# A change to a kernel

A Trainium2 kernel in raw Bass. Each change is traced through the code before it is run; then its result is given, and at the end why.

## The inputs

From the reference program:

~~~python
kernel_name = 'mk_vit_tower_cls_d1_tok_img256_r4_ca5121'
~~~

The reference program's inputs, by name, type and shape:

~~~text
x: float32 [128, 64, 64, 3]
cls_tok: float32 [1, 1, 64]
L0_tok_fc0_w: float32 [3, 32]
L0_tok_fc0_b: float32 [32]
L0_tok_sw0: float32 [32, 32, 20, 20]
L0_tok_cw0: float32 [32, 32]
L0_tok_cb0: float32 [32]
L0_tok_sw1: float32 [32, 32, 20, 20]
L0_tok_cw1: float32 [32, 32]
L0_tok_cb1: float32 [32]
L0_tok_sw2: float32 [32, 32, 20, 20]
L0_tok_cw2: float32 [32, 32]
L0_tok_cb2: float32 [32]
L0_tok_sw3: float32 [32, 32, 20, 20]
L0_tok_cw3: float32 [32, 32]
L0_tok_cb3: float32 [32]
L0_tok_fc1_w: float32 [32, 64]
L0_tok_fc1_b: float32 [64]
L0_tok_fc2_w: float32 [64, 1]
L0_tok_fc2_b: float32 [1]
L0_attn_in_w: float32 [64, 64]
L0_attn_in_b: float32 [64]
L0_attn_ln_g: float32 [64]
L0_attn_ln_b: float32 [64]
L0_attn_inproj_w: float32 [256, 64]
L0_attn_conv_w: float32 [128, 4]
L0_attn_conv_b: float32 [128]
L0_attn_xproj_w: float32 [48, 128]
L0_attn_dtproj_w: float32 [128, 16]
L0_attn_dtproj_b: float32 [128]
L0_attn_A_log: float32 [128, 16]
L0_attn_Dp: float32 [128]
L0_attn_outproj_w: float32 [64, 128]
L0_attn_out_w: float32 [64, 64]
L0_attn_out_b: float32 [64]
L0_attn_oln_g: float32 [64]
L0_attn_oln_b: float32 [64]
L0_ffn_gate_w: float32 [64, 16]
L0_ffn_gate_b: float32 [16]
L0_ffn_w1: float32 [16, 64, 128]
L0_ffn_b1: float32 [16, 128]
L0_ffn_w2: float32 [16, 128, 64]
L0_ffn_b2: float32 [16, 64]
L0_ffn_gamma: float32 [64]
L0_ffn_beta: float32 [64]
~~~

## The kernel

This version passes the check below. Parts that the changes do not touch are left out, as marked.

~~~python
import numpy as np
from contextlib import ExitStack
import concourse.bass as bass
from concourse import mybir
F32 = mybir.dt.float32
ACT = mybir.ActivationFunctionType
ALU = mybir.AluOpType
P = 128
B, H, W, CH, CIN = 128, 64, 64, 32, 3
M = 20
KR = 2 * M
CHUNK = 16
GI = 4
NG = CHUNK // GI
NCHUNK = B // CHUNK
LAYERS = 4
NB = 8
BC = 512
J = 4
KG = M // J
GX = NB * BC
DFT_N = 96
MIX_N = 96
MIX_K = 5
SK = M * 2 * CHUNK
FC1 = 64
def dft_constants():
    k, n = np.arange(M), np.arange(H)
    ang = 2 * np.pi * np.outer(n, k) / H
    cos, sin = np.cos(ang), np.sin(ang)
    fwd_w = np.zeros((P, DFT_N))
    fwd_re, fwd_im = np.zeros((P, DFT_N)), np.zeros((P, DFT_N))
    inv_h = np.zeros((P, P))
    inv_w = np.zeros((P, P))
    a = np.where(k == 0, 1.0, 2.0)
    for b in range(2):
        n0, k0 = 64 * b, KR * b
        fwd_w[n0:n0 + 64, k0:k0 + M] = cos / 8
        fwd_w[n0:n0 + 64, k0 + M:k0 + KR] = -sin / 8
        fwd_re[n0:n0 + 64, k0:k0 + KR:2] = cos / 8
        fwd_re[n0:n0 + 64, k0 + 1:k0 + KR:2] = -sin / 8
        fwd_im[n0:n0 + 64, k0:k0 + KR:2] = sin / 8
        fwd_im[n0:n0 + 64, k0 + 1:k0 + KR:2] = cos / 8
        inv_h[k0:k0 + KR:2, n0:n0 + 64] = cos.T / 8
        inv_h[k0 + 1:k0 + KR:2, n0:n0 + 64] = -sin.T / 8
        inv_w[k0:k0 + M, n0:n0 + 64] = (a * cos / 8).T
        inv_w[k0 + M:k0 + KR, n0:n0 + 64] = (-a * sin / 8).T
    return np.concatenate([fwd_w, fwd_re, fwd_im, inv_h, inv_w, np.eye(P)], 1).astype(np.float32)
def fno_program(nc, t, nchunk=NCHUNK):
    ctx = ExitStack()
    with ctx:
        def sb(name, shape):
            return ctx.enter_context(nc.sbuf_tensor(name, shape, F32))
        def sem(name):
            return ctx.enter_context(nc.semaphore(name))
        consts = sb("dft_consts", [P, 3 * DFT_N + 3 * P])
        fwd_w = consts[:, 0:DFT_N]
        fwd_h = [consts[:, DFT_N:2 * DFT_N], consts[:, 2 * DFT_N:3 * DFT_N]]
        inv_h = consts[:, 3 * DFT_N:3 * DFT_N + P]
        inv_w = consts[:, 3 * DFT_N + P:3 * DFT_N + 2 * P]
        ident = consts[:, 3 * DFT_N + 2 * P:3 * DFT_N + 3 * P]
        fc0_rhs = sb("fc0_rhs", [P, CH * 16])
        pw_rhs = sb("pw_rhs", [P, LAYERS, CH * J])
        dc_bias = sb("dc_bias", [CH, LAYERS, 2 * CHUNK])
# ... lines 65 to 68 left out
        fc2_bias = sb("fc2_bias", [P, 1])
        coords = sb("coords", [P, 2, NB * P])
        mix_w = sb("mix_w", [P, KG * M, P])
        S = sb("S", [P, 2, KG, CHUNK, M, 2])
        D = sb("D", [P, CH, 2 * KR])
        V = sb("V", [P, P, CH])
        x_T = sb("x_T", [P, CH, P])
        x_X = sb("x_X", [P, NG, GX])
        Y = sb("Y", [P, 2 * KR, CH])
        y_flat = Y[:, :, :].rearrange("p k c -> p (k c)")
        rows_out = y_flat[:, 0:NG * BC].rearrange("p (g n) -> p g n", g=NG)
        N_G1 = 8
        g1 = x_T[:, :, :].rearrange("p c n -> p (c n)").rearrange("p (a n) -> p a n", a=N_G1)
        ev = [ctx.enter_context(nc.psum_tensor(f"ev{i}", [P, BC], F32)) for i in range(4)]
        ga = [ctx.enter_context(nc.psum_tensor(f"ga{i}", [P, BC], F32)) for i in range(3)]
        fc2_ps = ctx.enter_context(nc.psum_tensor("fc2_ps", [P, BC], F32))
        N_EV, N_GA = len(ev), len(ga)
        cleared = sem("cleared")
        const_in = sem("const_in")
        bias_ready = sem("bias_ready")
        coords_in = [sem(f"coords_in{i}") for i in range(2)]
        mixw_in = sem("mixw_in")
        ev_ready = sem("ev_ready")
        ev_taken = sem("ev_taken")
        ga_ready = sem("ga_ready")
        ga_taken = sem("ga_taken")
        g1_used = sem("g1_used")
        rows_ready = sem("rows_ready")
        stored = sem("stored")
        TURN_D, INV_T, TURN_X, FWD_W, FWD_H, MIX_T = 5, 8, 8, 8, 2, KG * M // MIX_K
        TURN_V = TURN_S = TURN_X // 2
        EV_FIRST = NG * (TURN_V + FWD_W + FWD_H)
        EV_MID = MIX_T + NG * (TURN_D + INV_T + TURN_V + FWD_W + FWD_H)
        EV_LAST = MIX_T + NG * (TURN_D + INV_T + TURN_V)
        EV_CHUNK = EV_FIRST + (LAYERS - 1) * EV_MID + EV_LAST
        GA_MID = NG * (NB + TURN_S)
        G1_T = 16
        GA_LAST = NG * (NB + TURN_S + G1_T)
        GA_CHUNK = LAYERS * GA_MID + GA_LAST
        def phases(eng, run):
            def chunk_phases(chunk):
                ev_c, ga_c = chunk * EV_CHUNK, chunk * GA_CHUNK
                run("first", chunk, ev_c, ga_c, None)
                with eng.Fori(0, LAYERS - 1) as layer:
                    run("mid", chunk, ev_c + layer * EV_MID + EV_FIRST, ga_c + layer * GA_MID + GA_MID, layer)
                run("last", chunk, ev_c + (EV_FIRST + (LAYERS - 1) * EV_MID), ga_c + LAYERS * GA_MID, LAYERS - 1)
            with eng.Fori(0, nchunk) as chunk:
                chunk_phases(chunk)
        zeroed = [fc0_rhs[:, :], pw_rhs[:, :, :].rearrange("p a b -> p (a b)"),
                  fc2_lhs[:, :, :].rearrange("p a b -> p (a b)"),
                  mix_w[:, :, :].rearrange("p a b -> p (a b)"), D[:, :, :].rearrange("p a b -> p (a b)"),
                  V[:, :, :].rearrange("p a b -> p (a b)"),
# ... lines 121 to 123 left out
        def _(pool):
            for tile in zeroed:
                pool.memset(tile, 0.0).then_inc(cleared, 1)
            pool.memset(coords[:, :, :].rearrange("p a b -> p (a b)"), 1.0).then_inc(cleared, 1)
        once = [(consts[:, :], t["dft"])]
        for h in range(16):
# ... lines 130 to 132 left out
        for l in range(LAYERS):
            for q in range(J):
                once.append((pw_rhs[CH * q:CH * q + CH, l, CH * q:CH * q + CH], t["cw"][l]))
# ... lines 136 to 144 left out
        def _(sp):
            sp.wait_ge(cleared, len(zeroed) + 1)
            sp.nop().then_inc(stored, 16)
            def load_coords(chunk, g):
                sp.dma_start(coords[0:48, g % 2, :], t["coords"][bass.ds(chunk * NG + g, 1), :, :]
                             .rearrange("a p n -> (a p) n")).then_inc(coords_in[g % 2], 16)
            def load_mix(l):
                for j in range(J):
                    sp.dma_start(mix_w[CH * j:CH * j + CH, :, CH * j:CH * j + CH], t["sw"][l * J + j])\
                        .then_inc(mixw_in, 16)
            for g in range(2):
                load_coords(0, g)
            with nc.allow_non_contiguous_dma(reason="small weights, once"):
                for dst, src in once:
                    sp.dma_start(dst, src).then_inc(const_in, 16)
            load_mix(0)
            def chunk_loads(chunk, more):
                for g in range(2, NG):
                    sp.wait_ge(ga_taken, chunk * GA_CHUNK + (g - 2) * (NB + TURN_S) + NB + 1)
                    load_coords(chunk, g)
                if more:
                    for g in range(2):
                        sp.wait_ge(ga_taken, chunk * GA_CHUNK + (g + 2) * (NB + TURN_S) + NB + 1)
                        load_coords(chunk + 1, g)
                for l in range(1, LAYERS):
                    sp.wait_ge(ev_taken, chunk * EV_CHUNK + EV_FIRST + (l - 1) * EV_MID + MIX_T + 1)
                    load_mix(l)
                if more:
                    sp.wait_ge(ev_taken, chunk * EV_CHUNK + EV_FIRST + (LAYERS - 1) * EV_MID + MIX_T + 1)
                    load_mix(0)
                for g in range(NG):
                    sp.wait_ge(rows_ready, chunk * NG + g + 2)
                    rows = t["maps"][bass.ds(chunk * NG + g, 1), :, :].rearrange("a p n -> (a p n)")
                    rows = rows.rearrange("(b i q j w) -> j i q b w", b=2, i=NB, q=4, j=J)
                    for q in range(J):
                        sp.dma_start(rows[q], rows_out[CH * q:CH * q + NB, g, :]
                                     .rearrange("i (q b w) -> i q b w", q=4, b=2)).then_inc(stored, 16)
            if nchunk > 1:
                with sp.Fori(0, nchunk - 1) as chunk:
                    chunk_loads(chunk, True)
            chunk_loads(nchunk - 1, False)
            sp.wait_ge(stored, 16 * J * nchunk * NG + 16)
        @block.tensor
        def _(pe):
            pe.nop().then_inc(g1_used, 1)
            pe.nop().then_inc(g1_used, 1)
            pe.wait_ge(const_in, 16 * len(once))
            pe.wait_ge(bias_ready, 1)
            def run(kind, chunk, ev0, ga0, layer):
                n = {"ev": 0, "ga": 0}
                def ev_tile():
                    i = n["ev"]
                    pe.wait_ge(ev_taken, ev0 + max(i - N_EV + 1, 0) + 1)
                    n["ev"] += 1
                    return ev[i % N_EV]
                def ga_tile():
                    i = n["ga"]
                    pe.wait_ge(ga_taken, ga0 + max(i - N_GA + 1, 0) + 1)
                    n["ga"] += 1
                    return ga[i % N_GA]
                def mix():
                    if kind == "last":
                        pe.wait_ge(mixw_in, (chunk * LAYERS + LAYERS) * (16 * J))
                    else:
                        pe.wait_ge(mixw_in, (chunk * LAYERS + layer + 1) * (16 * J))
                    for i in range(MIX_T):
                        ps = ev_tile()
                        kg, k0 = i // (M // MIX_K), i % (M // MIX_K) * MIX_K
                        for k in range(MIX_K):
                            k1 = min(k0 + k, M - MIX_N // (2 * CHUNK))
                            out = ps[:, MIX_N * k:MIX_N * k + MIX_N]
                            dc = i == 0 and k == 0
                            last = pe.matmul(out, mix_w[:, kg * M + k0 + k, :],
                                             S[:, 0, kg, :, k1:k1 + MIX_N // (2 * CHUNK), :]
                                             .rearrange("p b k r -> p k b r"),
                                             start=True, stop=not dc)
                            if dc:
                                last = pe.matmul(out[:, 0:2 * CHUNK], ident[0:CH, :], dc_bias[:, bass.ds(layer, 1), :]
                                                 .rearrange("p a b -> p (a b)"), start=False, stop=True)
                        last.then_inc(ev_ready, 1)
                def turn_d(g):
                    for i in range(TURN_D):
                        ps = ev_tile()
                        for s in range(4):
                            u = 4 * i + s
                            b_hi, r, kg = u // (2 * KG), (u // KG) % 2, u % KG
                            b0 = g * GI + 2 * b_hi
                            rows = S[:, r, kg, b0:b0 + 2, :, :].rearrange("p b k r -> p (b k r)")
                            last = pe.transpose(ps[0:2 * KR, P * s:P * s + P], rows, ident)
                        last.then_inc(ev_ready, 1)
                def inverse_h(d_at):
                    pe.wait_ge(ev_taken, ev0 + d_at + 1)
                    for i in range(INV_T):
                        ps = ev_tile()
                        for s in range(4):
                            last = pe.matmul(ps[0:2 * KR, P * s:P * s + P], D[:, 4 * i + s, :], inv_h,
                                             start=True, stop=True)
                        last.then_inc(ev_ready, 1)
                    return n["ev"]
                def project_coords(g):
                    pe.wait_ge(coords_in[g % 2], (chunk * (NG // 2) + g // 2 + 1) * 16)
                    for i in range(NB):
                        ps = ga_tile()
                        pe.matmul(ps[:, :], coords[:, g % 2, P * i:P * i + P], fc0_rhs[:, :],
                                  start=True, stop=True).then_inc(ga_ready, 1)
                def inverse_w_and_pointwise(g, v_at):
                    pe.wait_ge(ev_taken, ev0 + v_at + 1)
                    for i in range(NB):
                        ps = ga_tile()
                        v = V[:, 16 * i:16 * i + 16, :].rearrange("p n c -> p (n c)")
                        pe.matmul(ps[:, :], inv_w, v, start=True, stop=False)
                        for q in range(4):
                            col = (4 * i + q) * P
                            last = pe.matmul(ps[:, P * q:P * q + P], x_X[:, g, col:col + P],
                                             pw_rhs[:, bass.ds(layer, 1), :].rearrange("p a n -> p (a n)"),
                                             start=False, stop=q == 3)
                        last.then_inc(ga_ready, 1)
                def turn_x(g):
                    written = n["ga"] - NB
                    for i in range(TURN_X):
                        pe.wait_ge(ga_taken, ga0 + written + i + 2)
                        ps = ga_tile() if i % 2 else ev_tile()
                        for q in range(4):
                            col = (4 * i + q) * P
                            last = pe.transpose(ps[:, P * q:P * q + P], x_X[:, g, col:col + P], ident)
                        last.then_inc(ga_ready if i % 2 else ev_ready, 1)
                    return n["ev"]
                def forward_w():
                    for i in range(FWD_W):
                        ps = ev_tile()
                        for s in range(4):
                            c = 4 * i + s
                            last = pe.matmul(ps[:, DFT_N * s:DFT_N * s + DFT_N],
                                             x_T[:, c, :], fwd_w, start=True, stop=True)
                        last.then_inc(ev_ready, 1)
                    return n["ev"]
                def forward_h(y_at):
                    pe.wait_ge(ev_taken, ev0 + y_at + 1)
                    for b_hi in range(FWD_H):
                        ps = ev_tile()
                        for kg in range(KG):
                            for r in range(2):
                                k0 = KR * b_hi + M * r + J * kg
                                last = pe.matmul(ps[:, DFT_N * kg:DFT_N * kg + DFT_N],
                                                 Y[:, k0:k0 + J, :].rearrange("p j c -> p (j c)"), fwd_h[r],
                                                 start=r == 0, stop=r == 1)
                        last.then_inc(ev_ready, 1)
                def head(g, x_at):
                    ga_base = n["ga"]
                    def fc2(i):
                        pe.wait_ge(ga_taken, ga0 + ga_base + J * i + J + 1)
                        if i == 0:
                            pe.wait_ge(rows_ready, chunk * NG + g + 1)
                        for q in range(J):
                            last = pe.matmul(fc2_ps[CH * q:CH * q + CH, :], fc2_lhs[:, i, :],
                                             g1[:, (J * i + q) % N_G1, :], start=i == 0, stop=i == NB // 2 - 1)
                        last.then_inc(g1_used, 1)
                    for i in range(NB // 2):
                        pe.wait_ge(ev_taken, ev0 + x_at - TURN_V + i + 2)
                        pe.wait_ge(ga_taken, ga0 + ga_base - TURN_S + i + 2)
                        for q in range(J):
                            ps = ga_tile()
                            r = CH * q
                            for half in range(2):
                                col = BC * (2 * i + half)
                                last = pe.matmul(ps[FC1 * half:FC1 * half + FC1, :], fc1_w[r:r + CH, :],
                                                 x_X[r:r + CH, g, col:col + BC], start=True, stop=True)
                            last.then_inc(ga_ready, 1)
                        if i >= 1:
                            fc2(i - 1)
                    fc2(NB // 2 - 1)
# ... lines 316 to 341 left out
        def _(dve):
# ... lines 343 to 349 left out
            def run(kind, chunk, ev0, ga0, layer):
                n = {"ev": 0}
                def ev_tile():
                    i = n["ev"]
                    dve.wait_ge(ev_ready, ev0 + i + 1)
                    n["ev"] += 1
                    return ev[i % N_EV]
                def take(dst, src):
                    dve.tensor_copy(dst, src).then_inc(ev_taken, 1)
                def mix():
                    for i in range(MIX_T):
                        ps = ev_tile()
                        kg, k0 = i // (M // MIX_K), i % (M // MIX_K) * MIX_K
                        z = ps[:, 0:MIX_K * MIX_N].rearrange("p (k n b r) -> p k n b r", k=MIX_K, r=2, b=CHUNK)
                        s = S[:, :, kg, :, k0:k0 + MIX_K, :].rearrange("p s b k r -> p s k b r")
                        own = [min(k0 + k, M - MIX_N // (2 * CHUNK)) for k in range(MIX_K)]
                        own = [k0 + k - own[k] for k in range(MIX_K)]
                        runs = [(0, MIX_K, 0)] if own[-1] == 0 else \
                            [(0, MIX_K - 2, 0), (MIX_K - 2, MIX_K - 1, 1), (MIX_K - 1, MIX_K, 2)]
                        for a, e, n_own in runs:
                            zz, ss = z[:, a:e, n_own], s[:, :, a:e]
                            dve.tensor_scalar(ss[:, 1, :, :, 1], zz[:, :, :, 0], -1.0, None, ALU.mult)
                            dve.tensor_copy(ss[:, 1, :, :, 0], zz[:, :, :, 1])
                            ins = dve.tensor_copy(ss[:, 0], zz)
                        ins.then_inc(ev_taken, 1)
                def turn_d():
                    for i in range(TURN_D):
                        take(D[0:2 * KR, :, 16 * i:16 * i + 16],
                             ev_tile()[0:2 * KR, :].rearrange("p (k c) -> p c k", c=CH))
                def inverse_h():
                    for i in range(INV_T):
                        take(V[0:2 * KR, :, 4 * i:4 * i + 4], ev_tile()[0:2 * KR, :].rearrange("p (c n) -> p n c", n=P))
                def turn_x(g):
                    for i in range(0, TURN_X, 2):
                        take(x_X[:, g, BC * i:BC * i + BC], ev_tile()[:, :])
                def forward_w():
                    for i in range(FWD_W):
                        ps = ev_tile()
                        take(Y[:, :, 4 * i:4 * i + 4],
                             ps[:, 0:4 * DFT_N].rearrange("p (c k) -> p k c", k=DFT_N)[:, 0:2 * KR, :])
                def forward_h(g):
                    for b_hi in range(FWD_H):
                        ps = ev_tile()
                        b0 = g * GI + 2 * b_hi
                        take(S[:, 0, :, b0:b0 + 2, :, :].rearrange("p g b k r -> p g (b k r)"),
                             ps[:, 0:KG * DFT_N].rearrange("p (g n) -> p g n", n=DFT_N)[:, :, 0:2 * KR])
                def maps(g):
                    dve.wait_ge(g1_used, chunk * (NG * J) + J * (g + 1) + 2)
                    dve.tensor_scalar(rows_out[:, g, :], fc2_ps[:, :], fc2_bias[:, :], None, ALU.add)\
                        .then_inc(rows_ready, 1)
                if kind != "first":
# ... lines 401 to 420 left out
        def _(act):
            act.wait_ge(const_in, 16 * len(once))
            act.nop().then_inc(ga_taken, 1)
            def run(kind, chunk, ev0, ga0, layer):
                n = 0
                for g in range(NG):
                    for i in range(NB):
                        act.wait_ge(ga_ready, ga0 + n + 1)
                        f = ACT.Copy if kind == "first" else ACT.Gelu
                        x_new = act.activation(x_X[:, g, BC * i:BC * i + BC], ga[n % N_GA][:, :], f)
                        if kind != "last":
                            x_new = act.activation(x_T[:, :, 16 * i:16 * i + 16],
                                                   ga[n % N_GA][:, :].rearrange("p (n c) -> p c n", c=CH), f)
                        x_new.then_inc(ga_taken, 1)
                        n += 1
                    for i in range(1, TURN_X, 2):
                        act.wait_ge(ga_ready, ga0 + n + 1)
                        act.activation(x_X[:, g, BC * i:BC * i + BC], ga[n % N_GA][:, :], ACT.Copy)\
                            .then_inc(ga_taken, 1)
                        n += 1
                    if kind == "last":
                        for m in range(G1_T):
                            act.wait_ge(ga_ready, ga0 + n + 1)
                            act.wait_ge(g1_used, chunk * (NG * J) + J * g + m // J + 1)
                            act.activation(g1[:, m % N_G1, :], ga[n % N_GA][:, :], ACT.Gelu, bias=fc1_bias[:, :])\
                                .then_inc(ga_taken, 1)
                            n += 1
            phases(act, run)
DM, DI, DS, DTR, DC, WS = 64, 128, 16, 16, 4, 32
SEQ = H + 1
BLK = 2048
NBLK = B * H // BLK
TAIL = B
NTOK = B * SEQ
SUB = 1024
NE, FF = 16, 128
EPS = 1e-5
BF16 = mybir.dt.bfloat16
U32 = mybir.dt.uint32
def token_program(nc, t):
    ctx = ExitStack()
    with ctx:
        def sb(name, shape, dt=F32):
            return ctx.enter_context(nc.sbuf_tensor(name, shape, dt))
        padded = []
        def wide(name, cols):
            tile = sb(name, [P, cols])
            padded.append(tile[:, :])
            return tile, tile[0:DM, :]
        table = {}
        def sem(name, per_block=0):
            table[name] = (ctx.enter_context(nc.semaphore(name)), per_block)
            return name
# ... lines 474 to 482 left out
        def column(name, n, src):
            return load(name, [n, 1], src.rearrange("(p a) -> p a", a=1))
        ident = load("t_ident", [P, P], t["dft"][:, 3 * DFT_N + 2 * P:3 * DFT_N + 3 * P])
# ... lines 486 to 498 left out
        A = load("A", [DI, DS], t["A_log"])
# ... lines 500 to 514 left out
        h0_all, h0 = wide("h0", BLK)
# ... lines 516 to 541 left out
        psA = ctx.enter_context(nc.psum_tensor("psA", [P, BLK], F32))
        psB = ctx.enter_context(nc.psum_tensor("psB", [P, BLK], F32))
        N_ZERO = 5 + len(padded)
        NSUB = BLK // SUB
        NS_ALL = NSUB * DS
        NTL = BLK // BC
        weights_in, zeroed = sem("weights_in"), sem("zeroed")
# ... lines 549 to 590 left out
        CHAIN = 34
# ... lines 592 to 598 left out
        def stand_alone(eng):
            eng.nop().then_inc(S_(wait_passed), 1)
# ... lines 601 to 615 left out
        def S_(name):
            return table[name][0]
        def cut(w):
            return [(c, min(BC, w - c)) for c in range(0, w, BC)]
# ... lines 620 to 626 left out
        def _(pool):
            pool.nop().then_inc(S_(raw_free), 1)
            pool.memset(eps[:, :], EPS).then_inc(S_(zeroed), 1)
            for d in decay:
                pool.memset(d[:, :], 0.0).then_inc(S_(zeroed), 1)
            pool.memset(parts[:, :], 0.0).then_inc(S_(zeroed), 1)
            for tile in padded:
                pool.memset(tile, 0.0).then_inc(S_(zeroed), 1)
            pool.memset(sel[:, :, :].rearrange("p a b -> p (a b)"), 0.0).then_inc(S_(zeroed), 1)
        @block.sync
        def _(sp):
            sp.wait_ge(S_(zeroed), N_ZERO)
            with nc.allow_non_contiguous_dma(reason="small weights, once"):
                for dst, src in loads:
                    sp.dma_start(dst[tuple(slice(None) for _ in dst.shape)], src).then_inc(S_(weights_in), 16)
                sp.dma_start(gate_b[:, :], t["gate_b"].rearrange("(a e) -> a e", a=1).to_broadcast([P, NE]))\
                    .then_inc(S_(weights_in), 16)
            sp.nop().then_inc(S_(stored), 16)
            gpb = B // GI // NBLK
            def body(blk, w, win):
                if w == BLK:
                    sp.wait_ge(S_(raw_free), blk + 1)
                    src = t["maps"][bass.ds(blk * gpb, gpb), :, :].rearrange("g p n -> (g p n)")
                    sp.dma_start(raw[:, :, :], src.rearrange("(j n w) -> n j w", n=P, w=W)).then_inc(S_(maps_in), 16)
                sp.wait_ge(S_(out_ready), blk + 2)
                sp.dma_start(t["out"][:, bass.ds(blk * BLK, w)], nrm[:, 0:w]).then_inc(S_(stored), 16)
            blocks(sp, body)
            sp.wait_ge(S_(stored), 16 * (NBLK + 2))
# ... lines 655 to 957 left out
def lay_out(x):
# ... lines 959 to 961 left out
    sw = np.stack([f[f"L0_tok_sw{i}"] for i in range(LAYERS)])
    sw = sw.reshape(LAYERS, CH, CH, M, KG, J).transpose(0, 5, 1, 4, 3, 2).reshape(LAYERS * J, CH, KG * M, CH)
    out = {
# ... lines 965 to 971 left out
        "iota": np.tile(np.arange(NE, dtype=np.float32), (P, 1)),
# ... lines 973 to 984 left out
def declare(nc, arrays):
    return {k: nc.dram_tensor(f"in_{k}", v.shape, mybir.dt.from_np(v.dtype), kind="ExternalInput").ap()
            for k, v in arrays.items()}
def kernel(**inputs):
# ... lines 989 to 993 left out
    t["maps"] = nc.dram_tensor("maps", (B // GI, P, P), F32).ap()
    t["out"] = nc.dram_tensor("out", (DM, NTOK), F32, kind="ExternalOutput").ap()
# ... lines 996 to 1004 left out
~~~

## The check

Each version is built for the chip and then run in the instruction-level simulator with its race detector on. The run must end, and the outputs must be finite and agree with the reference within bounds. A version can fail by a data race, a semaphore race, a deadlock, NaN or inf, wrong values, a read of memory that it has not written, or a refusal by the build. The simulator fills memory that was never written with NaN and refuses most reads of bytes that still belong to an earlier tile.

## Change 1, to the kernel above

~~~diff
--- before.py
+++ after.py
@@ -20,10 +20,11 @@
 KG = M // J
 GX = NB * BC
 DFT_N = 96
-MIX_N = 96
-MIX_K = 5
-SK = M * 2 * CHUNK
+MIX_N = 2 * CHUNK
+MIX_K = M // 2
+FWD_C = [(0, 12), (12, 24), (24, CH)]
 FC1 = 64
+HALF = 64
 def dft_constants():
     k, n = np.arange(M), np.arange(H)
     ang = 2 * np.pi * np.outer(n, k) / H
@@ -56,20 +57,21 @@
         consts = sb("dft_consts", [P, 3 * DFT_N + 3 * P])
         fwd_w = consts[:, 0:DFT_N]
         fwd_h = [consts[:, DFT_N:2 * DFT_N], consts[:, 2 * DFT_N:3 * DFT_N]]
-        inv_h = consts[:, 3 * DFT_N:3 * DFT_N + P]
-        inv_w = consts[:, 3 * DFT_N + P:3 * DFT_N + 2 * P]
+        inv_h = sb("inv_h", [P, H])
+        inv_w = sb("inv_w", [P, W])
         ident = consts[:, 3 * DFT_N + 2 * P:3 * DFT_N + 3 * P]
         fc0_rhs = sb("fc0_rhs", [P, CH * 16])
-        pw_rhs = sb("pw_rhs", [P, LAYERS, CH * J])
+        pw_all = sb("pw_all", [P, LAYERS, HALF])
+        pw_rhs = sb("pw_rhs", [P, HALF])
         dc_bias = sb("dc_bias", [CH, LAYERS, 2 * CHUNK])
         cb_raw = sb("cb_raw", [CH, LAYERS])
         fc1_w = sb("fc1_w", [P, FC1])
         fc1_bias = sb("fc1_bias", [P, 1])
         fc2_lhs = sb("fc2_lhs", [P, NB // 2, CH])
         fc2_bias = sb("fc2_bias", [P, 1])
-        coords = sb("coords", [P, 2, NB * P])
-        mix_w = sb("mix_w", [P, KG * M, P])
-        S = sb("S", [P, 2, KG, CHUNK, M, 2])
+        coords = sb("coords", [P, NB * P])
+        mix_w = sb("mix_w", [P, KG * M, HALF])
+        S = sb("S", [P, 2, KG, CHUNK, HALF])
         D = sb("D", [P, CH, 2 * KR])
         V = sb("V", [P, P, CH])
         x_T = sb("x_T", [P, CH, P])
@@ -80,26 +82,26 @@
         N_G1 = 8
         g1 = x_T[:, :, :].rearrange("p c n -> p (c n)").rearrange("p (a n) -> p a n", a=N_G1)
         ev = [ctx.enter_context(nc.psum_tensor(f"ev{i}", [P, BC], F32)) for i in range(4)]
-        ga = [ctx.enter_context(nc.psum_tensor(f"ga{i}", [P, BC], F32)) for i in range(3)]
-        fc2_ps = ctx.enter_context(nc.psum_tensor("fc2_ps", [P, BC], F32))
+        ga = [ctx.enter_context(nc.psum_tensor(f"ga{i}", [P, BC], F32)) for i in range(4)]
         N_EV, N_GA = len(ev), len(ga)
         cleared = sem("cleared")
         const_in = sem("const_in")
         bias_ready = sem("bias_ready")
-        coords_in = [sem(f"coords_in{i}") for i in range(2)]
+        coords_in = sem("coords_in")
         mixw_in = sem("mixw_in")
         ev_ready = sem("ev_ready")
         ev_taken = sem("ev_taken")
         ga_ready = sem("ga_ready")
         ga_taken = sem("ga_taken")
         g1_used = sem("g1_used")
+        wait_passed = sem("fno_wait_passed")
         rows_ready = sem("rows_ready")
         stored = sem("stored")
-        TURN_D, INV_T, TURN_X, FWD_W, FWD_H, MIX_T = 5, 8, 8, 8, 2, KG * M // MIX_K
+        TURN_D, INV_T, TURN_X, FWD_W, FWD_H, MIX_T = 5, 8, 8, 2 * len(FWD_C), 2, KG * M // MIX_K
         TURN_V = TURN_S = TURN_X // 2
         EV_FIRST = NG * (TURN_V + FWD_W + FWD_H)
         EV_MID = MIX_T + NG * (TURN_D + INV_T + TURN_V + FWD_W + FWD_H)
-        EV_LAST = MIX_T + NG * (TURN_D + INV_T + TURN_V)
+        EV_LAST = MIX_T + NG * (TURN_D + INV_T + TURN_V + 1)
         EV_CHUNK = EV_FIRST + (LAYERS - 1) * EV_MID + EV_LAST
         GA_MID = NG * (NB + TURN_S)
         G1_T = 16
@@ -114,25 +116,29 @@
                 run("last", chunk, ev_c + (EV_FIRST + (LAYERS - 1) * EV_MID), ga_c + LAYERS * GA_MID, LAYERS - 1)
             with eng.Fori(0, nchunk) as chunk:
                 chunk_phases(chunk)
-        zeroed = [fc0_rhs[:, :], pw_rhs[:, :, :].rearrange("p a b -> p (a b)"),
+        zeroed = [fc0_rhs[:, :], pw_all[:, :, :].rearrange("p a b -> p (a b)"),
                   fc2_lhs[:, :, :].rearrange("p a b -> p (a b)"),
                   mix_w[:, :, :].rearrange("p a b -> p (a b)"), D[:, :, :].rearrange("p a b -> p (a b)"),
-                  V[:, :, :].rearrange("p a b -> p (a b)"),
+                  S[:, :, :, :, :].rearrange("p a g b k -> p (a g b k)"), V[:, :, :].rearrange("p a b -> p (a b)"),
                   dc_bias[:, :, :].rearrange("p a b -> p (a b)")]
         block = ctx.enter_context(nc.Block())
         @block.gpsimd
         def _(pool):
             for tile in zeroed:
                 pool.memset(tile, 0.0).then_inc(cleared, 1)
-            pool.memset(coords[:, :, :].rearrange("p a b -> p (a b)"), 1.0).then_inc(cleared, 1)
+            pool.memset(coords[:, :], 1.0).then_inc(cleared, 1)
         once = [(consts[:, :], t["dft"])]
+        for b in range(2):
+            once.append((inv_h[H * b:H * b + KR, :], t["dft"][0:KR, 3 * DFT_N:3 * DFT_N + H]))
+            once.append((inv_w[W * b:W * b + KR, :], t["dft"][0:KR, 3 * DFT_N + P:3 * DFT_N + P + W]))
         for h in range(16):
             once.append((fc0_rhs[3 * h:3 * h + 3, CH * h:CH * h + CH], t["fc0_w"]))
         once.append((fc0_rhs[48:49, :].rearrange("p (h c) -> p h c", c=CH),
                      t["fc0_b"].rearrange("(a x c) -> a x c", a=1, x=1).to_broadcast([1, 16, CH])))
         for l in range(LAYERS):
             for q in range(J):
-                once.append((pw_rhs[CH * q:CH * q + CH, l, CH * q:CH * q + CH], t["cw"][l]))
+                n2 = q % 2
+                once.append((pw_all[CH * q:CH * q + CH, l, CH * n2:CH * n2 + CH], t["cw"][l]))
             once.append((cb_raw[:, l:l + 1], t["cb"][l].rearrange("(c a) -> c a", a=1)))
         for q in range(J):
             once.append((fc1_w[CH * q:CH * q + CH, :], t["fc1_w"]))
@@ -146,26 +152,25 @@
             sp.wait_ge(cleared, len(zeroed) + 1)
             sp.nop().then_inc(stored, 16)
             def load_coords(chunk, g):
-                sp.dma_start(coords[0:48, g % 2, :], t["coords"][bass.ds(chunk * NG + g, 1), :, :]
-                             .rearrange("a p n -> (a p) n")).then_inc(coords_in[g % 2], 16)
+                sp.dma_start(coords[0:48, :], t["coords"][bass.ds(chunk * NG + g, 1), :, :]
+                             .rearrange("a p n -> (a p) n")).then_inc(coords_in, 16)
             def load_mix(l):
                 for j in range(J):
-                    sp.dma_start(mix_w[CH * j:CH * j + CH, :, CH * j:CH * j + CH], t["sw"][l * J + j])\
+                    j2 = j % 2
+                    sp.dma_start(mix_w[CH * j:CH * j + CH, :, CH * j2:CH * j2 + CH], t["sw"][l * J + j])\
                         .then_inc(mixw_in, 16)
-            for g in range(2):
-                load_coords(0, g)
+            load_coords(0, 0)
             with nc.allow_non_contiguous_dma(reason="small weights, once"):
                 for dst, src in once:
                     sp.dma_start(dst, src).then_inc(const_in, 16)
             load_mix(0)
             def chunk_loads(chunk, more):
-                for g in range(2, NG):
-                    sp.wait_ge(ga_taken, chunk * GA_CHUNK + (g - 2) * (NB + TURN_S) + NB + 1)
+                for g in range(1, NG):
+                    sp.wait_ge(ga_taken, chunk * GA_CHUNK + (g - 1) * (NB + TURN_S) + NB + 1)
                     load_coords(chunk, g)
                 if more:
-                    for g in range(2):
-                        sp.wait_ge(ga_taken, chunk * GA_CHUNK + (g + 2) * (NB + TURN_S) + NB + 1)
-                        load_coords(chunk + 1, g)
+                    sp.wait_ge(ga_taken, chunk * GA_CHUNK + (NG - 1) * (NB + TURN_S) + NB + 1)
+                    load_coords(chunk + 1, 0)
                 for l in range(1, LAYERS):
                     sp.wait_ge(ev_taken, chunk * EV_CHUNK + EV_FIRST + (l - 1) * EV_MID + MIX_T + 1)
                     load_mix(l)
@@ -175,9 +180,9 @@
                 for g in range(NG):
                     sp.wait_ge(rows_ready, chunk * NG + g + 2)
                     rows = t["maps"][bass.ds(chunk * NG + g, 1), :, :].rearrange("a p n -> (a p n)")
-                    rows = rows.rearrange("(b i q j w) -> j i q b w", b=2, i=NB, q=4, j=J)
+                    rows = rows.rearrange("(b a i q n w) -> a n i q b w", b=2, a=2, i=NB, q=4, n=2)
                     for q in range(J):
-                        sp.dma_start(rows[q], rows_out[CH * q:CH * q + NB, g, :]
+                        sp.dma_start(rows[q // 2, q % 2], rows_out[CH * q:CH * q + NB, g, :]
                                      .rearrange("i (q b w) -> i q b w", q=4, b=2)).then_inc(stored, 16)
             if nchunk > 1:
                 with sp.Fori(0, nchunk - 1) as chunk:
@@ -186,7 +191,6 @@
             sp.wait_ge(stored, 16 * J * nchunk * NG + 16)
         @block.tensor
         def _(pe):
-            pe.nop().then_inc(g1_used, 1)
             pe.nop().then_inc(g1_used, 1)
             pe.wait_ge(const_in, 16 * len(once))
             pe.wait_ge(bias_ready, 1)
@@ -202,6 +206,20 @@
                     pe.wait_ge(ga_taken, ga0 + max(i - N_GA + 1, 0) + 1)
                     n["ga"] += 1
                     return ga[i % N_GA]
+                def ev_pair():
+                    i = n["ev"]
+                    pe.wait_ge(ev_taken, ev0 + max(i - N_EV + 2, 0) + 1)
+                    n["ev"] += 2
+                    passed()
+                    return [ev[i % N_EV], ev[(i + 1) % N_EV]]
+                def ga_pair():
+                    i = n["ga"]
+                    pe.wait_ge(ga_taken, ga0 + max(i - N_GA + 2, 0) + 1)
+                    n["ga"] += 2
+                    passed()
+                    return [ga[i % N_GA], ga[(i + 1) % N_GA]]
+                def passed():
+                    pe.nop().then_inc(wait_passed, 1)
                 def mix():
                     if kind == "last":
                         pe.wait_ge(mixw_in, (chunk * LAYERS + LAYERS) * (16 * J))
@@ -209,60 +227,74 @@
                         pe.wait_ge(mixw_in, (chunk * LAYERS + layer + 1) * (16 * J))
                     for i in range(MIX_T):
                         ps = ev_tile()
+                        passed()
                         kg, k0 = i // (M // MIX_K), i % (M // MIX_K) * MIX_K
                         for k in range(MIX_K):
-                            k1 = min(k0 + k, M - MIX_N // (2 * CHUNK))
-                            out = ps[:, MIX_N * k:MIX_N * k + MIX_N]
-                            dc = i == 0 and k == 0
-                            last = pe.matmul(out, mix_w[:, kg * M + k0 + k, :],
-                                             S[:, 0, kg, :, k1:k1 + MIX_N // (2 * CHUNK), :]
-                                             .rearrange("p b k r -> p k b r"),
-                                             start=True, stop=not dc)
-                            if dc:
-                                last = pe.matmul(out[:, 0:2 * CHUNK], ident[0:CH, :], dc_bias[:, bass.ds(layer, 1), :]
-                                                 .rearrange("p a b -> p (a b)"), start=False, stop=True)
+                            for jj in range(2):
+                                h = slice(HALF * jj, HALF * jj + HALF)
+                                last = pe.matmul(ps[h, MIX_N * k:MIX_N * k + MIX_N], mix_w[h, kg * M + k0 + k, :],
+                                                 S[h, 0, kg, :, 2 * (k0 + k):2 * (k0 + k) + 2], start=True, stop=True)
+                            if i == 0 and k == 0:
+                                last = pe.matmul(ps[:, 0:MIX_N], ident[0:CH, :], dc_bias[:, bass.ds(layer, 1), :]
+                                                 .rearrange("p a b -> p (a b)"), start=False, stop=True,
+                                                 skip_group_check=True)
                         last.then_inc(ev_ready, 1)
                 def turn_d(g):
                     for i in range(TURN_D):
                         ps = ev_tile()
                         for s in range(4):
                             u = 4 * i + s
-                            b_hi, r, kg = u // (2 * KG), (u // KG) % 2, u % KG
-                            b0 = g * GI + 2 * b_hi
-                            rows = S[:, r, kg, b0:b0 + 2, :, :].rearrange("p b k r -> p (b k r)")
-                            last = pe.transpose(ps[0:2 * KR, P * s:P * s + P], rows, ident)
+                            bc, r, kg = u // (2 * KG), (u // KG) % 2, u % KG
+                            b0 = g * GI + 2 * bc
+                            rows = S[:, r, kg, b0:b0 + 2, :].rearrange("p b k -> p (b k)")
+                            last = pe.transpose(ps[:, P * s:P * s + P], rows, ident)
                         last.then_inc(ev_ready, 1)
                 def inverse_h(d_at):
                     pe.wait_ge(ev_taken, ev0 + d_at + 1)
-                    for i in range(INV_T):
-                        ps = ev_tile()
-                        for s in range(4):
-                            last = pe.matmul(ps[0:2 * KR, P * s:P * s + P], D[:, 4 * i + s, :], inv_h,
-                                             start=True, stop=True)
-                        last.then_inc(ev_ready, 1)
+                    for i in range(0, INV_T, 2):
+                        pair = ev_pair()
+                        for s in range(8):
+                            for bp, ps in enumerate(pair):
+                                r = HALF * bp
+                                for bc in range(2):
+                                    last = pe.matmul(ps[HALF * bc:HALF * bc + KR, H * s:H * s + H],
+                                                     D[r:r + KR, 4 * i + s, KR * bc:KR * bc + KR], inv_h[r:r + KR, :],
+                                                     start=True, stop=True)
+                                if s == 7:
+                                    last.then_inc(ev_ready, 1)
                     return n["ev"]
                 def project_coords(g):
-                    pe.wait_ge(coords_in[g % 2], (chunk * (NG // 2) + g // 2 + 1) * 16)
+                    pe.wait_ge(coords_in, (chunk * NG + g + 1) * 16)
                     for i in range(NB):
                         ps = ga_tile()
-                        pe.matmul(ps[:, :], coords[:, g % 2, P * i:P * i + P], fc0_rhs[:, :],
+                        at = NB // 2 * (i % 2) + i // 2
+                        pe.matmul(ps[:, :], coords[:, P * at:P * at + P], fc0_rhs[:, :],
                                   start=True, stop=True).then_inc(ga_ready, 1)
                 def inverse_w_and_pointwise(g, v_at):
                     pe.wait_ge(ev_taken, ev0 + v_at + 1)
-                    for i in range(NB):
-                        ps = ga_tile()
-                        v = V[:, 16 * i:16 * i + 16, :].rearrange("p n c -> p (n c)")
-                        pe.matmul(ps[:, :], inv_w, v, start=True, stop=False)
-                        for q in range(4):
-                            col = (4 * i + q) * P
-                            last = pe.matmul(ps[:, P * q:P * q + P], x_X[:, g, col:col + P],
-                                             pw_rhs[:, bass.ds(layer, 1), :].rearrange("p a n -> p (a n)"),
-                                             start=False, stop=q == 3)
-                        last.then_inc(ga_ready, 1)
+                    for i in range(NB // 2):
+                        pair = ga_pair()
+                        for bp in range(2):
+                            for bc, ps in enumerate(pair):
+                                r, n0 = HALF * bc, H * bp + 16 * i
+                                pe.matmul(ps[HALF * bp:HALF * bp + HALF, :], inv_w[r:r + KR, :],
+                                          V[r:r + KR, n0:n0 + 16, :].rearrange("p n c -> p (n c)"),
+                                          start=True, stop=True)
+                        for s in range(8):
+                            for bc, ps in enumerate(pair):
+                                r = HALF * bc
+                                for bp in range(2):
+                                    col = (8 * i + s) * P + HALF * bp
+                                    last = pe.matmul(ps[HALF * bp:HALF * bp + HALF, HALF * s:HALF * s + HALF],
+                                                     x_X[r:r + HALF, g, col:col + HALF], pw_rhs[r:r + HALF, :],
+                                                     start=False, stop=True, skip_group_check=True)
+                                if s == 7:
+                                    last.then_inc(ga_ready, 1)
                 def turn_x(g):
                     written = n["ga"] - NB
                     for i in range(TURN_X):
-                        pe.wait_ge(ga_taken, ga0 + written + i + 2)
+                        pe.wait_ge(ga_taken, ga0 + written + 2 * (i // 2) + 3)
+                        passed()
                         ps = ga_tile() if i % 2 else ev_tile()
                         for q in range(4):
                             col = (4 * i + q) * P
@@ -270,40 +302,53 @@
                         last.then_inc(ga_ready if i % 2 else ev_ready, 1)
                     return n["ev"]
                 def forward_w():
-                    for i in range(FWD_W):
-                        ps = ev_tile()
-                        for s in range(4):
-                            c = 4 * i + s
-                            last = pe.matmul(ps[:, DFT_N * s:DFT_N * s + DFT_N],
-                                             x_T[:, c, :], fwd_w, start=True, stop=True)
-                        last.then_inc(ev_ready, 1)
+                    for c0, c1 in FWD_C:
+                        pair = ev_pair()
+                        for c in range(c0, c1):
+                            for bp, ps in enumerate(pair):
+                                r = HALF * bp
+                                for bc in range(2):
+                                    last = pe.matmul(ps[HALF * bc:HALF * bc + HALF, KR * (c - c0):KR * (c - c0) + KR],
+                                                     x_T[r:r + HALF, c, HALF * bc:HALF * bc + HALF],
+                                                     fwd_w[r:r + HALF, KR * bp:KR * bp + KR], start=True, stop=True)
+                                if c == c1 - 1:
+                                    last.then_inc(ev_ready, 1)
                     return n["ev"]
                 def forward_h(y_at):
                     pe.wait_ge(ev_taken, ev0 + y_at + 1)
-                    for b_hi in range(FWD_H):
-                        ps = ev_tile()
+                    pair = ev_pair()
+                    for bp in range(2):
                         for kg in range(KG):
                             for r in range(2):
-                                k0 = KR * b_hi + M * r + J * kg
-                                last = pe.matmul(ps[:, DFT_N * kg:DFT_N * kg + DFT_N],
-                                                 Y[:, k0:k0 + J, :].rearrange("p j c -> p (j c)"), fwd_h[r],
-                                                 start=r == 0, stop=r == 1)
-                        last.then_inc(ev_ready, 1)
+                                for bc, ps in enumerate(pair):
+                                    p0 = HALF * bc
+                                    col = KR * (KG * bp + kg)
+                                    for jj in range(2):
+                                        k0 = KR * bp + M * r + J * kg + 2 * jj
+                                        last = pe.matmul(ps[HALF * jj:HALF * jj + HALF, col:col + KR],
+                                                         Y[p0:p0 + HALF, k0:k0 + 2, :].rearrange("p j c -> p (j c)"),
+                                                         fwd_h[r][p0:p0 + HALF, KR * bc:KR * bc + KR],
+                                                         start=r == 0, stop=r == 1)
+                                    if bp == 1 and kg == KG - 1 and r == 1:
+                                        last.then_inc(ev_ready, 1)
                 def head(g, x_at):
                     ga_base = n["ga"]
+                    fc2_ps = ev_tile()
+                    passed()
                     def fc2(i):
                         pe.wait_ge(ga_taken, ga0 + ga_base + J * i + J + 1)
-                        if i == 0:
-                            pe.wait_ge(rows_ready, chunk * NG + g + 1)
+                        passed()
                         for q in range(J):
                             last = pe.matmul(fc2_ps[CH * q:CH * q + CH, :], fc2_lhs[:, i, :],
                                              g1[:, (J * i + q) % N_G1, :], start=i == 0, stop=i == NB // 2 - 1)
-                        last.then_inc(g1_used, 1)
+                        last.then_inc(g1_used if i < NB // 2 - 1 else ev_ready, 1)
                     for i in range(NB // 2):
                         pe.wait_ge(ev_taken, ev0 + x_at - TURN_V + i + 2)
                         pe.wait_ge(ga_taken, ga0 + ga_base - TURN_S + i + 2)
+                        passed()
                         for q in range(J):
                             ps = ga_tile()
+                            passed()
                             r = CH * q
                             for half in range(2):
                                 col = BC * (2 * i + half)
@@ -359,44 +404,39 @@
                 def mix():
                     for i in range(MIX_T):
                         ps = ev_tile()
+                        if i == 0:
+                            dve.tensor_copy(pw_rhs[:, :], pw_all[:, bass.ds(layer, 1), :].rearrange("p a n -> p (a n)"))
                         kg, k0 = i // (M // MIX_K), i % (M // MIX_K) * MIX_K
-                        z = ps[:, 0:MIX_K * MIX_N].rearrange("p (k n b r) -> p k n b r", k=MIX_K, r=2, b=CHUNK)
-                        s = S[:, :, kg, :, k0:k0 + MIX_K, :].rearrange("p s b k r -> p s k b r")
-                        own = [min(k0 + k, M - MIX_N // (2 * CHUNK)) for k in range(MIX_K)]
-                        own = [k0 + k - own[k] for k in range(MIX_K)]
-                        runs = [(0, MIX_K, 0)] if own[-1] == 0 else \
-                            [(0, MIX_K - 2, 0), (MIX_K - 2, MIX_K - 1, 1), (MIX_K - 1, MIX_K, 2)]
-                        for a, e, n_own in runs:
-                            zz, ss = z[:, a:e, n_own], s[:, :, a:e]
-                            dve.tensor_scalar(ss[:, 1, :, :, 1], zz[:, :, :, 0], -1.0, None, ALU.mult)
-                            dve.tensor_copy(ss[:, 1, :, :, 0], zz[:, :, :, 1])
-                            ins = dve.tensor_copy(ss[:, 0], zz)
-                        ins.then_inc(ev_taken, 1)
+                        z = ps[:, 0:MIX_K * MIX_N].rearrange("p (k b r) -> p b k r", k=MIX_K, r=2)
+                        s = S[:, :, kg, :, 2 * k0:2 * (k0 + MIX_K)].rearrange("p s b (k r) -> p s b k r", r=2)
+                        dve.tensor_scalar(s[:, 1, :, :, 1], z[:, :, :, 0], -1.0, None, ALU.mult)
+                        dve.tensor_copy(s[:, 1, :, :, 0], z[:, :, :, 1])
+                        take(s[:, 0], z)
                 def turn_d():
                     for i in range(TURN_D):
-                        take(D[0:2 * KR, :, 16 * i:16 * i + 16],
-                             ev_tile()[0:2 * KR, :].rearrange("p (k c) -> p c k", c=CH))
+                        take(D[:, :, 16 * i:16 * i + 16], ev_tile()[:, :].rearrange("p (k c) -> p c k", c=CH))
                 def inverse_h():
                     for i in range(INV_T):
-                        take(V[0:2 * KR, :, 4 * i:4 * i + 4], ev_tile()[0:2 * KR, :].rearrange("p (c n) -> p n c", n=P))
+                        bp, c0 = i % 2, 8 * (i // 2)
+                        take(V[0:HALF + KR, H * bp:H * bp + H, c0:c0 + 8],
+                             ev_tile()[0:HALF + KR, :].rearrange("p (c n) -> p n c", n=H))
                 def turn_x(g):
                     for i in range(0, TURN_X, 2):
                         take(x_X[:, g, BC * i:BC * i + BC], ev_tile()[:, :])
                 def forward_w():
-                    for i in range(FWD_W):
-                        ps = ev_tile()
-                        take(Y[:, :, 4 * i:4 * i + 4],
-                             ps[:, 0:4 * DFT_N].rearrange("p (c k) -> p k c", k=DFT_N)[:, 0:2 * KR, :])
+                    for c0, c1 in FWD_C:
+                        for bp in range(2):
+                            take(Y[:, KR * bp:KR * bp + KR, c0:c1],
+                                 ev_tile()[:, 0:KR * (c1 - c0)].rearrange("p (c k) -> p k c", k=KR))
                 def forward_h(g):
-                    for b_hi in range(FWD_H):
-                        ps = ev_tile()
-                        b0 = g * GI + 2 * b_hi
-                        take(S[:, 0, :, b0:b0 + 2, :, :].rearrange("p g b k r -> p g (b k r)"),
-                             ps[:, 0:KG * DFT_N].rearrange("p (g n) -> p g n", n=DFT_N)[:, :, 0:2 * KR])
+                    for bc in range(2):
+                        b0 = g * GI + 2 * bc
+                        take(S[:, 0, :, b0:b0 + 2, 0:KR].rearrange("p g b k -> p b g k"),
+                             ev_tile()[:, 0:2 * KG * KR].rearrange("p (b g k) -> p b g k", b=2, g=KG))
                 def maps(g):
-                    dve.wait_ge(g1_used, chunk * (NG * J) + J * (g + 1) + 2)
-                    dve.tensor_scalar(rows_out[:, g, :], fc2_ps[:, :], fc2_bias[:, :], None, ALU.add)\
+                    dve.tensor_scalar(rows_out[:, g, :], ev_tile()[:, :], fc2_bias[:, :], None, ALU.add)\
                         .then_inc(rows_ready, 1)
+                    dve.nop().then_inc(ev_taken, 1)
                 if kind != "first":
                     mix()
                     turn_d()
@@ -427,9 +467,12 @@
                     for i in range(NB):
                         act.wait_ge(ga_ready, ga0 + n + 1)
                         f = ACT.Copy if kind == "first" else ACT.Gelu
-                        x_new = act.activation(x_X[:, g, BC * i:BC * i + BC], ga[n % N_GA][:, :], f)
+                        bc, h0 = i % 2, 16 * (i // 2)
+                        blocks = x_X[:, g, 2 * BC * (i // 2):2 * BC * (i // 2) + 2 * BC]
+                        x_new = act.activation(blocks.rearrange("p (s a n) -> p s a n", s=8, a=2)[:, :, bc, :],
+                                               ga[n % N_GA][:, :].rearrange("p (s n) -> p s n", s=8), f)
                         if kind != "last":
-                            x_new = act.activation(x_T[:, :, 16 * i:16 * i + 16],
+                            x_new = act.activation(x_T[:, :, H * bc + h0:H * bc + h0 + 16],
                                                    ga[n % N_GA][:, :].rearrange("p (n c) -> p c n", c=CH), f)
                         x_new.then_inc(ga_taken, 1)
                         n += 1
@@ -441,7 +484,10 @@
                     if kind == "last":
                         for m in range(G1_T):
                             act.wait_ge(ga_ready, ga0 + n + 1)
-                            act.wait_ge(g1_used, chunk * (NG * J) + J * g + m // J + 1)
+                            if m // J == 1:
+                                act.wait_ge(rows_ready, chunk * NG + g + 1)
+                            else:
+                                act.wait_ge(g1_used, chunk * (NG * (J - 1)) + (J - 1) * g + max(m // J - 1, 0) + 1)
                             act.activation(g1[:, m % N_G1, :], ga[n % N_GA][:, :], ACT.Gelu, bias=fc1_bias[:, :])\
                                 .then_inc(ga_taken, 1)
                             n += 1
~~~

### Trace

1. Diff hunks in order.
- Constants: `MIX_N` 32, `MIX_K` 10, `FWD_C` with three channel ranges, `HALF` 64.
- SBUF: new `inv_h`, `inv_w`, `pw_all`; smaller `pw_rhs`, `coords`, `mix_w`; `S` rows padded to 64.
- PSUM: `fc2_ps` goes and `ga` gets a fourth bank. `coords_in` becomes one semaphore; `fno_wait_passed` is new.
- Counts: `FWD_W` 6, `MIX_T` 10, one more ev tile per group in `EV_LAST`.
- Pool: `S` is zeroed. Sync: new weight loads, single coords buffer, new `maps` row order.
- PE: `ev_pair`, `ga_pair` and `passed`; mix, turn_d, inverse_h, project_coords, inverse_w_and_pointwise, turn_x, forward_w, forward_h and head now use half-array matmuls.
- DVE: matching copies, a `pw_rhs` copy, `maps` on an ev tile with a trailing nop.
- ACT: new `x_X` and `x_T` slices, changed g1 waits.

2. Space per partition. `coords` loses 4096 bytes, `mix_w` loses 25600, `S` gains 15360 (25600 to 40960), the pointwise weights lose 768, and the inverse matrices add 512. The total shrinks, and PSUM stays at 4 + 4 banks.

3. Are the new constants written before use? `inv_h[H * b:H * b + KR, :]` and `inv_w` rows 0..39 and 64..103 come from `once`, and PE waits for `16 * len(once)`. Every reader uses `r:r + KR`. `pw_rhs` is written by DVE at mix tile 0. PE reads it after `ev_taken` for V, a later DVE count. The next overwrite follows the next layer's mix tile 0, which PE issues after the pointwise matmuls. These accesses hold.

4. Coords. Load g waits for `(g - 1) * (NB + TURN_S) + NB + 1`, so group 0's eight tiles are taken (count 9) before load 1. PE waits for `(chunk * NG + g + 1) * 16`: 16, 32, 48, 64 in chunk 0. With `at = NB // 2 * (i % 2) + i // 2`, tiles run 0, 4, 1, 5 and so on, giving bc = i % 2. The maps order `(b a i q n w)` is 2·2·8·4·2·64 = 16384 elements with a = bc and height 8i + 2q + n. This agrees with the former image order.

5. Mix. Tile 0 covers kg 0, k 0..9, columns 0..319; tile 9 covers kg 4, k 10..19. DVE's `(k b r)` view matches. The DC matmul uses `ident[0:CH, :]`, rows 0..31, and writes all 128 partitions of the bank right after the jj = 1 matmul, which uses rows 64..127 and writes partitions 64..127. Is this two row tiles in one bank × quadrant? Yes, with nothing but queue order between them. In its PSUM page the Trainium skill reports that such writes raise a collision. This is a real concern, though whether the simulator models it is unknown.

6. turn_d and inverse_h. D's free index is 40·bc + 20·r + 4·kg + j, and its partition is 64·bp + 2k + r. DVE reads `ev_tile()[0:HALF + KR, :]`, which includes partitions 40..63 that these matmuls do not write. The four first-phase turn_x ev tiles filled all of ev0..ev3, so the bytes are old but written. They go to V rows that no matmul reads. No failure here.

7. forward_w and forward_h. 12 channels × 40 = 480 columns, and the last range has 320. In both functions each member of the pair belongs to one row half, so row tiles use separate banks. forward_h starts at r = 0 and adds at r = 1; the other jj start clears only the other two quadrants. `S` receives columns 0..39, and the padding was zeroed. Correct values.

8. Pair waits. For `ga_pair` at i = 0 the wait is ga0 + 1; at i = 2, ga0 + 1; at i = 4, ga0 + 3 (tiles 0 and 1 taken); at i = 6, ga0 + 5. Bank reuse is guarded without a cycle. turn_x waits for written + 3, +3, +5, ... +9, so both halves of a block are present.

9. inverse_w_and_pointwise against ACT, pair i = 0. PE's loop ends with s = 7:
 `for bc, ps in enumerate(pair):` ... `x_X[r:r + HALF, g, col:col + HALF]` ... `if s == 7: last.then_inc(ga_ready, 1)`.
 The order is: bc 0, bp 0 and bp 1, then `ga_ready` for tile 0; only afterwards bc 1, bp 0 and bp 1. Those two read `x_X[64:128, g, 896:960]` and `x_X[64:128, g, 960:1024]`.

10. What may ACT do once tile 0 is ready? It waits for `ga_ready >= ga0 + n + 1`, that is ga0 + 1 in group 0. It then writes `blocks.rearrange("p (s a n) -> p s a n", s=8, a=2)[:, :, bc, :]` with bc = 0. That is all 128 partitions, columns 128s + 0..63 for s = 0..7. At s = 7 these are columns 896..959, including partitions 64..127. PE's bc 1, bp 0 matmul reads exactly those bytes.

11. Does any line order the two? ACT's only wait before that activation is the one on `ga_ready`. `passed()` increments `wait_passed`, on which no printed ACT line waits, and ACT writes the range in one instruction. In the old code tile i's increment came after every read of its own 512 columns, and ACT wrote only those columns. Now one tile's ACT write covers columns that both bc matmuls read. Middle pair i = 2 (blocks 16..23) overlaps at block 23, columns 2944..3007; last pair i = 3 at block 31, columns 3968..4031. The overlap occurs for every group of every mid and last phase. It is an unordered PE read against an ACT write in SBUF.

12. Same early-increment pattern elsewhere. In inverse_h and forward_w, DVE writes V or Y while PE reads D or x_T: disjoint buffers. In forward_h, tile bc 0's increment precedes the final bc 1 matmuls, but DVE writes only S while PE reads Y. These close.

13. maps. `tensor_scalar(...).then_inc(rows_ready, 1)` is followed by `dve.nop().then_inc(ev_taken, 1)`. The nop is a sequencer instruction, and the Trainium skill's PSUM page says its increment is no completion signal. PE's reuse of that ev bank four tiles later waits only on `ev_taken`, so it can overlap DVE's read. The printed lines leave this second data race open; the group dispatch order is left out.

14. g1 waits. There are three `g1_used` increments per group plus the initial one. m = 0 waits for 3g + 1, which covers the previous fc2(2); m = 4 uses `rows_ready`; m = 8 and m = 12 wait for fc2(0) and fc2(1). Sound; the `rows_ready` seed is in unseen lines.

15. Weighing. Steps 9 to 11 show an unordered write and read of the same `x_X` bytes on every schedule. Its first occurrence is in layer 0's inverse step. Steps 5 and 13 add possible PSUM conflicts of the same class, step 5's arising earlier if modelled. Values and counts otherwise hold, so a data race is the expected first report.

Verdict before the run: it fails with a data race (chance of passing: 6 in 100).

### Result

The version failed with a data race.

~~~text
RaceCondition: Single-core race (core 0)
WRITE(x_X) without proper synchronization with prior op READ(x_X) which is PE instruction #1376, but this WRITE is only synchronized with PE instructions through #1375.
Prior Instruction I-2165 :  PE Matmult out=[dt.float32@ga1_set+448:[[512, 64], [1, 64]]] in=[dt.float32@pw_rhs_set+4096:[[64, 64], [1, 64]], dt.float32@x_X_set+1049472:[[16384, 64], [1, 64]]] start_tensor_calc=False stop_tensor_calc=True tile_size=(64, 64) tile_position=(64, 0) 
Current Instruction I-8234 : ACT Activation wait:S[ga_ready]>=R[Activation_tmp_8231] out=[dt.float32@x_X_set:[[16384, 128], [128, 8], [1, 64]]] in=[dt.float32@ga0_set:[[512, 128], [1, 512]], 0, 1, 0] func=ActivationFunctionType.Gelu 
~~~

## Trying a fix

Steps 9 to 11 found this fault. PE #1376 (I-2165) reads `x_X_set+1049472`, partition 64, column 896: s = 7, bc 1, bp 0. I-8234 writes columns 128s + 0..63, ordered only through #1375, tile 0's increment. Step 13's nop likewise releases `ev_taken` early.

~~~diff
--- before.py
+++ after.py
@@ -282,13 +282,13 @@
                                           start=True, stop=True)
                         for s in range(8):
-                            for bc, ps in enumerate(pair):
-                                r = HALF * bc
-                                for bp in range(2):
+                            for bp in range(2):
+                                for bc, ps in enumerate(pair):
+                                    r = HALF * bc
                                     col = (8 * i + s) * P + HALF * bp
                                     last = pe.matmul(ps[HALF * bp:HALF * bp + HALF, HALF * s:HALF * s + HALF],
                                                      x_X[r:r + HALF, g, col:col + HALF], pw_rhs[r:r + HALF, :],
                                                      start=False, stop=True, skip_group_check=True)
-                                if s == 7:
-                                    last.then_inc(ga_ready, 1)
+                                    if s == 7 and bp == 1:
+                                        last.then_inc(ga_ready, 1)
                 def turn_x(g):
                     written = n["ga"] - NB
@@ -437,4 +437,5 @@
                     dve.tensor_scalar(rows_out[:, g, :], ev_tile()[:, :], fc2_bias[:, :], None, ALU.add)\
                         .then_inc(rows_ready, 1)
+                    dve.wait_ge(rows_ready, chunk * NG + g + 2)
                     dve.nop().then_inc(ev_taken, 1)
                 if kind != "first":
~~~

With bp outside bc, both bp 0 reads precede tile 0's increment, and all reads precede tile 1's; each increment still follows its bank's last write, and the counts stay. The nop now waits for the count that Sync uses for this group's rows, so a deadlock would need a different seed in left-out lines. The main risk is a later race hidden so far, such as one in the left-out group order or around the DC matmul of step 5. Chance of passing: 76 in 100.

The patched version passed the check.

The run bears out the loop order: with bp outside bc the message is gone. The patch cures the `x_X` fault without an extra wait and keeps both increments, though tile 0's comes one matmul later. The `rows_ready` wait was not tested alone, and its count leans on a seed in left-out lines. The patched version was not run on a chip. The row tiles of step 5 in `mix` are unchanged.

## Why change 1 failed

The deciding rule comes from the message: the write must be synchronized with the earlier read. An increment releases only the matmuls up to the one that carries it, and ACT's wait asks for no more.

In the original kernel each tile's increment followed all reads of its own 512 columns, and ACT wrote only those.

Chip harm is unclear: ACT reaches column 896 only after 448 elements, so the timing likely favours the read. Nothing guarantees it.

The trace in hindsight. Steps 9 to 11 decided it, down to the matmul, partitions and columns that the message gives.

Step 1 is wrong that every function it lists now uses half-array matmuls: `turn_d` and `turn_x` still transpose with the full `ident`, `project_coords` keeps its full matmul, and the matmuls in `head` keep their shapes. The verdict does not rest on this.

Step 5 overstates one point: "such writes raise a collision". The Trainium skill's measured case is row tiles of one tiling mode. Here a 64-row tile precedes a 32-row, 128-column matmul; for row tiles in general it says that they cannot access one PSUM bank at the same time and that software must synchronize them. The same mix lines stand in the patched version, whose simulator pass does not settle the chip.

Step 13's second fault was not reported by the first run, which stopped earlier. The patched version closes it by a wait: DVE's nop raises `ev_taken` only after `rows_ready` has reached the group's count, and the `tensor_scalar` itself raises that count. No run shows whether the check would have reported the bare nop.

Step 13 leaves the group dispatch order open and step 14 the `rows_ready` seed, both in left-out lines.

To carry over. When matmuls of two output tiles are interleaved and each tile has its own increment, check whether a consumer released by the first increment overwrites an input that the second tile's remaining matmuls still read.
